# A change to a kernel

A Trainium2 kernel in Tile for eight cores. Each change is traced through the code before it is run; then its result is given, and at the end why.

## The inputs

From the reference program:

~~~python
kernel_name = 'mk_prb_d2_jaxref_r8_932597'
~~~

The reference program's inputs, by name, type and shape, before any split over the cores:

~~~text
L0_attn_x: bfloat16 [2, 1024, 512]
L0_attn_Wq: bfloat16 [512, 512]
L0_attn_bq: bfloat16 [512]
L0_attn_Wk: bfloat16 [512, 16]
L0_attn_bk: bfloat16 [16]
L0_attn_Wv: bfloat16 [512, 16]
L0_attn_bv: bfloat16 [16]
L0_attn_Wo: bfloat16 [512, 512]
L0_attn_bo: bfloat16 [512]
L0_ffn_w_gate_up: bfloat16 [2752, 512]
L0_ffn_w_down: bfloat16 [512, 1376]
L1_attn_Wq: bfloat16 [512, 512]
L1_attn_Wk: bfloat16 [512, 128]
L1_attn_Wv: bfloat16 [512, 128]
L1_attn_Wo: bfloat16 [512, 512]
L1_ffn_W_base: bfloat16 [512, 512]
L1_ffn_b_base: bfloat16 [512]
L1_ffn_W_router: bfloat16 [8, 512]
L1_ffn_lora_A: bfloat16 [8, 16, 512]
L1_ffn_lora_B: bfloat16 [8, 512, 16]
~~~

## The kernel

This version passes the check below. Parts that the changes do not touch are left out, as marked.

~~~python
import numpy as np
from concourse import bass, mybir
BF = mybir.dt.bfloat16
F32 = mybir.dt.float32
U32 = mybir.dt.uint32
ACT = mybir.ActivationFunctionType
OP = mybir.AluOpType
EPS = 1e-5
WGU = 4 * 344
WMI = 4 * 81
WDN = 12 * 64
WLB = 64
WTOT = WGU + WMI + WDN + WLB
OM = WGU
OD = WGU + WMI
OL = WGU + WMI + WDN
KV0 = 256 + 34
KV1 = 128 + 136
def input_shard_spec():
    s = ("core_a", "core_b", "hbm")
    return {
        "L0_ffn_w_gate_up": (s, None),
        "L0_ffn_w_down": (s, None),
        "L1_ffn_W_base": (s, None),
        "L1_ffn_W_router": (s, None),
        "L1_ffn_lora_A": (s, None, None),
        "L1_ffn_lora_B": (None, s, None),
    }
def _rope_tables():
    inv = 1.0 / 10000.0 ** (np.arange(0, 16, 2, dtype=np.float32) / np.float32(16))
    ang = np.arange(1024, dtype=np.float32)[:, None] * inv[None, :].astype(np.float32)
    cos, sin = np.cos(ang).astype(np.float32), np.sin(ang).astype(np.float32)
    r = np.arange(128)
    pair = (r % 16) // 2
    c = cos[:, pair].T
    s = sin[:, pair].T * np.where(r % 2 == 0, 1.0, -1.0)[:, None]
    both = np.stack([c, s]).astype(np.float32)
    return np.ascontiguousarray(both.reshape(2, 128, 8, 128).transpose(2, 1, 0, 3))
def _perm():
    p = np.zeros((128, 128), np.float32)
    r = np.arange(128)
    p[r, r ^ 1] = 1.0
    return p
def _fallback_tables():
    q = 128.0 * np.arange(8, dtype=np.float32)[:, None, None] + np.arange(128, dtype=np.float32)[None, :, None]
    rel = q - 128.0 * np.arange(8, dtype=np.float32)[None, None, :]
    return np.ascontiguousarray(rel), np.tile(np.arange(128, dtype=np.float32), (128, 1))
def _core_table():
    t = np.zeros((8, 128, 8), np.float32)
    r = np.arange(128)
    for pid in range(8):
        j = pid % 4
        for k in range(1, 4):
            t[pid, :, k - 1] = 1.0 if (j + k) % 4 > j else 0.0
            t[pid, :, k + 2] = 1.0 - t[pid, 0, k - 1]
        t[pid, :, 6] = (r // 16) % 2 == 0
        t[pid, :, 7] = (r // 16) % 2 == 1
    return t
def kernel(tc, ins, outs):
# ... lines 60 to 64 left out
    with ExitStack() as es:
# ... lines 66 to 71 left out
        psM = es.enter_context(tc.psum_pool(name="psM", bufs=2))
        def T(name, shape, dt=BF):
            return pool.tile(list(shape), dt, name=name)
# ... lines 75 to 95 left out
        def bcast(k, dst, src):
            cc.remote_dma_broadcast_einops(dst, src, remote_sem=sems[k], repeat="R p f -> S p R f")
            cc.wait_inc(sems[k], 16, acquire=[dst])
# ... lines 99 to 104 left out
        es.enter_context(tc.manual_schedule())
        inv = T("inv", [128, 256])
        nc.vector.memset(inv[:], 1.0 / 128.0)
        warm = T("warm", [128, 512])
        nc.vector.memset(warm[:], 0.5)
        wps = psS3.tile([128, 1536], F32, name="s3")
        for n in range(11):
            nc.tensor.matmul(wps[:, 512 * (n % 3) : 512 * (n % 3) + 512], lhsT=inv[:, 0:128], rhs=warm[:], start=True, stop=True)
        xs = [T("xB", [128, 512]), T("xA", [128, 512])]
        for c in range(2):
            nc.sync.dma_start(out=xs[c][:], in_=x[bass.ds(offs[c], 128), :])
        def ld(name, shape, src, eng=None, dt=BF):
            t = T(name, shape, dt)
            (eng or nc.sync).dma_start(out=t[:], in_=src)
            return t
        def row(name, src, n, eng=None):
            return ld(name, [128, n], src[:].unsqueeze(0).to_broadcast([128, n]), eng)
# ... lines 122 to 174 left out
        nc.gpsimd.affine_select(
            out=ident[:], in_=ident[:], pattern=[[-1, 128]], compare_op=OP.not_equal, fill=1.0, base=0, channel_multiplier=1
        )
        tri = T("tri", [128, 512])
        nc.gpsimd.memset(tri[:], 0.0)
        nc.gpsimd.affine_select(
            out=tri[:].rearrange("p (c n) -> p c n", n=128), in_=tri[:].rearrange("p (c n) -> p c n", n=128),
            pattern=[[0, 4], [1, 128]], compare_op=OP.is_ge, fill=-1.0e30, base=0, channel_multiplier=-1,
        )
        pv = nc.vector.partition_id()
# ... lines 185 to 202 left out
        def misc(shape, dt=F32):
            return psM.tile(shape, dt, name="misc")
        def ln_stats(src):
            st = work.tile([128, 6], F32, name="bnst")
            nc.vector.bn_stats(st[:], src)
            mv = work.tile([128, 2], F32, name="bnmv")
            nc.vector.bn_aggr(mv[:], st[:])
            ve = work.tile([128, 1], F32, name="bnve")
            nc.vector.tensor_scalar(out=ve[:], in0=mv[:, 1:2], scalar1=EPS, scalar2=None, op0=OP.add)
            rs = work.tile([128, 1], F32, name="bnrs")
            nc.gpsimd.tensor_tensor(out=rs[:], in0=ve[:], in1=mhalf[:], op=OP.pow)
            return mv, rs
        def ln_apply(src, mr):
            xn = work.tile([128, 512], BF, name="xn")
            nc.vector.tensor_scalar(
                out=xn[:], in0=src, scalar1=mr[0][:, 0:1], scalar2=mr[1][:, 0:1], op0=OP.subtract, op1=OP.mult
            )
            return xn
        def ln_T(xn, tp):
            for k in range(4):
                nc.tensor.transpose(tp[:, k, :], xn[:, 128 * k : 128 * k + 128], ident[:])
        xnT = T("xnT", [128, 4, 2, 128])
        Q0 = [T("Q0B", [128, 2, 4, 128]), T("Q0A", [128, 2, 4, 128])]
        kvp = psA.tile([128, 512], F32, name="acc")
        def k0():
            xa = [xnT[:, k].rearrange("p c n -> p (c n)") for k in range(4)]
            for k in range(4):
                nc.tensor.matmul(kvp[:, 0:256], lhsT=wkr[:, k], rhs=xa[k], start=(k == 0), stop=False)
            nc.tensor.matmul(kvp[:, 0:256], lhsT=bkr[:], rhs=inv[:], start=False, stop=True)
        def v0():
            for c in range(2):
                for k in range(4):
                    nc.tensor.matmul(
                        kvp[:, 256 + 16 * c : 272 + 16 * c], lhsT=xnT[:, k, c], rhs=wv[:, k], start=(k == 0), stop=False,
                        skip_group_check=True,
                    )
                nc.tensor.matmul(
                    kvp[:, 256 + 16 * c : 272 + 16 * c], lhsT=inv[:, 0:128], rhs=bv[:], start=False, stop=True, skip_group_check=True
                )
            nc.vector.tensor_copy(kvs0[:, 0:256], kvp[:, 0:256])
# ... lines 243 to 245 left out
        def q0_mm(c, qp, ct, o=0):
            for k in range(4):
                nc.tensor.matmul(qp[:, ct - o, :], lhsT=wq[:, k, 128 * ct : 128 * ct + 128], rhs=xnT[:, k, c], start=(k == 0), stop=False)
            nc.tensor.matmul(qp[:, ct - o, :], lhsT=bq[:, 128 * ct : 128 * ct + 128], rhs=inv[:, 0:128], start=False, stop=True)
        def q0_ev(c, qp):
            for a in range(2):
                nc.vector.tensor_scalar(
                    out=Q0[c][:, a], in0=qp[:], scalar1=ctab[:, 6 + a : 7 + a], scalar2=None, op0=OP.mult
                )
# ... lines 255 to 260 left out
        gps = [psS3.tile([128, 688], BF, name="s3"), psS2.tile([128, 688], BF, name="s2")]
        def wt_gu(kk):
            tp = gps[kk][:].rearrange("p (a b) -> p a b", a=2)
            for kl in range(2):
                k = 2 * kk + kl
                for t, sz in ((0, 128), (1, 128), (2, 88)):
                    nc.tensor.transpose(
                        tp[:, kl, 128 * t : 128 * t + sz], st_gu[0:sz, t, 128 * k : 128 * k + 128], ident[0:sz, 0:sz]
                    )
            nc.scalar.activation(wsend[:, 688 * kk : 688 * kk + 688], gps[kk][:], ACT.Copy)
        def wt_m():
            tp = misc([128, 4, 82], BF)
            for k in range(4):
                nc.tensor.transpose(tp[:, k, 0:81], st_m[:, 128 * k : 128 * k + 128], ident[0:81, 0:81])
            nc.vector.tensor_copy(wsendm[:, 0:WMI].rearrange("p (k c) -> p k c", k=4), tp[:, :, 0:81])
        def wt_dn():
            box = {}
            def part(h):
                if h == 0:
                    box["tp"] = misc([128, 4, 3, 64], BF)
                tp = box["tp"]
                for r in (2 * h, 2 * h + 1):
                    for t, sz in ((0, 128), (1, 128), (2, 88)):
                        i0 = 344 * r + 128 * t
                        nc.tensor.transpose(tp[0:sz, r, t, :], st_dn[:, i0 : i0 + sz], ident[0:64, 0:64])
                if h == 1:
                    dst = wsendd[:].rearrange("p (r t c) -> p r t c", r=4, t=3)
                    nc.vector.tensor_scalar(out=dst[:, :, 0:2, :], in0=tp[:, :, 0:2, :], scalar1=0.5, scalar2=None, op0=OP.mult)
                    nc.vector.tensor_scalar(out=dst[0:88, :, 2, :], in0=tp[0:88, :, 2, :], scalar1=0.5, scalar2=None, op0=OP.mult)
                    bcast(8, every_d[:], wsendd[:])
            return [lambda: part(0), lambda: part(1)]
        def wt_lb():
            tp = misc([128, 64], BF)
            nc.tensor.transpose(tp[:], st_lb[:].rearrange("p e r -> p (e r)"), ident[0:64, 0:64])
            nc.vector.tensor_copy(wsendm[:, WMI : WMI + WLB], tp[:])
            bcast(9, every_m[:], wsendm[:])
        mrB = ln_stats(xs[0][:])
        mrA = ln_stats(xs[1][:])
        xnB = ln_apply(xs[0][:], mrB)
        xnA = ln_apply(xs[1][:], mrA)
        wt_gu(0)
        bcast(1, every_g0[:], wsend[:, 0:344])
        tps = [misc([128, 4, 128], BF) for _ in range(2)]
        ln_T(xnB, tps[0])
        nc.vector.tensor_copy(xnT[:, :, 0, :], tps[0][:])
        ln_T(xnA, tps[1])
        nc.vector.tensor_copy(xnT[:, :, 1, :], tps[1][:])
        wt_gu(1)
        k0()
        v0()
        bcast(0, every_kv0[:], kvs0[:])
        qpB = [misc([128, 2, 128]) for _ in range(2)]
        for ct in range(4):
            q0_mm(0, qpB[ct // 2], ct, 2 * (ct // 2))
        nc.scalar.activation(Q0[0][:, 0, 0:2], qpB[0][:], ACT.Copy, scale=ctab[:, 6:7])
        nc.vector.tensor_scalar(out=Q0[0][:, 0, 2:4], in0=qpB[1][:], scalar1=ctab[:, 6:7], scalar2=None, op0=OP.mult)
        for h in range(2):
            nc.vector.tensor_scalar(
                out=Q0[0][:, 1, 2 * h : 2 * h + 2], in0=qpB[h][:], scalar1=ctab[:, 7:8], scalar2=None, op0=OP.mult
            )
        bcast(7, every_g1[:], wsend[:, 344:1376])
        def gu_w(R, t, sz, k):
            if k == 0:
                return every_g0[:, R, 128 * t : 128 * t + sz]
            return every_g1[:, R, 344 * (k - 1) + 128 * t : 344 * (k - 1) + 128 * t + sz]
        def mi_w(k, c0, c1):
            return every_m[:, :, 81 * k + c0 : 81 * k + c1]
        hT = T("hT", [128, 12, 2, 128])
        def ffn_tile(idx):
            R, t = idx // 3, idx % 3
            sz = 88 if t == 2 else 128
            box = {}
            def mm(u):
                fp = misc([128, 256])
                for k in range(4):
                    nc.tensor.matmul(
                        fp[0:sz], lhsT=gu_w(R + 4 * u, t, sz, k), rhs=xnT[:, k].rearrange("p c n -> p (c n)"),
                        start=(k == 0), stop=(k == 3),
                    )
                return fp
            def p0():
                g = mm(0)
                th = work.tile([128, 256], F32, name="th")
                nc.scalar.activation(th[0:sz], g[0:sz], ACT.Tanh, scale=0.5)
                box["g"], box["th"] = g, th
            def p1():
                g, th = box["g"], box["th"]
                t1 = work.tile([128, 256], F32, name="t1")
                nc.vector.scalar_tensor_tensor(out=t1[0:sz], in0=th[0:sz], scalar=1.0, in1=g[0:sz], op0=OP.add, op1=OP.mult)
                u = mm(1)
                nc.vector.tensor_tensor(out=hT[0:sz, idx].rearrange("p c n -> p (c n)"), in0=t1[0:sz], in1=u[0:sz], op=OP.mult)
            return [p0, p1]
        okt = T("okt", [128, 12, 16], F32)
        nc.gpsimd.memset(okt[:], 1.0)
        nphase = [0]
        class Stream:
            def __init__(self):
                self.q = []
                self.cols = 0
                self.slot = 0
                self.lag = []
                self.fill = []
                self.ncap = 0
                self.warm = {}
                self.pre = None
            def cap(self):
                return 1536 if self.ncap % 2 == 0 else 1024
            def tile(self):
                if self.pre is None:
                    if self.cap() == 1536:
                        self.pre = psS3.tile([128, 1536], F32, name="s3")
                    else:
                        self.pre = psS2.tile([128, 1024], F32, name="s2")
                return self.pre
            def prewarm(self, k):
                t = self.tile()
                for _ in range(k):
                    nc.tensor.matmul(t[:, 0:512], lhsT=inv[:, 0:128], rhs=warm[:], start=True, stop=True)
            def add(self, u):
                self.q.append(u)
                self.cols += u["cols"]
                if self.cols >= self.cap():
                    self.emit()
            def emit(self):
                if not self.q:
                    return
                us, n, cap = self.q, self.cols, self.cap()
                self.q, self.cols = [], 0
                s = self.tile()
                self.pre = None
                self.ncap += 1
                for _ in range(self.warm.get(self.slot, 0)):
                    nc.tensor.matmul(s[:, 0:512], lhsT=inv[:, 0:128], rhs=warm[:], start=True, stop=True)
                o = 0
                for u in us:
                    i = u["i"]
                    nc.tensor.matmul(
                        s[:, o : o + u["cols"]], lhsT=u["k"]()[32 * i : 32 * i + 32, :], rhs=u["q"]()[32 * i : 32 * i + 32],
                        start=(o % 512 == 0), stop=True, tile_position=(32 * i, 0), skip_group_check=True,
                    )
                    u["o"] = o
                    o += u["cols"]
                o = 0
                while o < len(us):
                    if us[o].get("mask"):
                        e = o
                        while e < len(us) and us[e].get("mask") and us[e]["o"] // 512 == us[o]["o"] // 512:
                            e += 1
                        a0, a1 = us[o]["o"], us[e - 1]["o"] + us[e - 1]["cols"]
                        nc.tensor.matmul(
                            s[:, a0:a1], lhsT=ident[:], rhs=tri[:, 0 : a1 - a0], start=False, stop=True, skip_group_check=True
                        )
                        o = e
                    else:
                        o += 1
                p = ppool.tile([128, 1536], BF, name="p")
                nc.scalar.activation(p[:, 0:n], s[:, 0:n], ACT.Exp, scale=0.25)
                self.lag.append((us, p))
                if len(self.lag) > 2:
                    self.flush()
                self.run_fill()
                self.slot += 1
            def later(self, k, f):
                self.fill.append((self.slot + k, f))
            def run_fill(self):
                self.fill.sort(key=lambda e: e[0])
                while self.fill and self.fill[0][0] <= self.slot:
                    self.fill.pop(0)[1]()
            def flush(self):
                us, p = self.lag.pop(0)
                for u in us:
                    for acc, dst, v in u["av"]:
                        t = acc.get()
                        acc["left"] -= 1
                        for n in range(u["cols"] // 128):
                            nc.tensor.matmul(
                                dst(t, u["h"] + n), lhsT=p[:, u["o"] + 128 * n : u["o"] + 128 * n + 128], rhs=v(u["i"], u["a"]),
                                start=(acc["first"] and n == 0), stop=(acc["left"] == 0 and n == u["cols"] // 128 - 1),
                                skip_group_check=True,
                            )
                        acc["first"] = False
                    for acc, dst, v in u["av"]:
                        for (lft, fn) in list(acc["ends"]):
                            if acc["left"] <= lft:
                                acc["ends"].remove((lft, fn))
                                fn(acc.get())
            def drain(self):
                self.emit()
                while self.lag:
                    self.flush()
                    self.slot += 1
                    self.run_fill()
                while self.fill:
                    self.fill.pop(0)[1]()
        class Acc(dict):
            def __init__(self, left):
                super().__init__(left=left, first=True, ends=[], t=None)
            def get(self):
                if self["t"] is None:
                    self["t"] = psA.tile([128, 16, 17], F32, name="acc")
                return self["t"]
        def dst_h(t, h):
            return t[:, h, :]
        def dst_a(t, h):
            return t[:, 2 * h + 1, :]
        def dst_2(t, h):
            return t[:].rearrange("p h d -> p (h d)")[:, 34 * h : 34 * h + 34]
        st = Stream()
        def normalize(acc, dst, ni, ncol):
            nh = ni * ncol
            r = work.tile([128, 16], F32, name="rden")
            nc.vector.reciprocal(r[:, 0:nh], acc[:, :, 16])
            nc.vector.tensor_tensor(
                out=dst, in0=acc[:, :, 0:16].rearrange("p (i c) d -> p i c d", c=ncol),
                in1=r[:, 0:nh].rearrange("p (i c) -> p i c", c=ncol).unsqueeze(3).to_broadcast([128, ni, ncol, 16]), op=OP.mult,
            )
            nc.vector.tensor_tensor(out=okt[:, nphase[0], 0:nh], in0=acc[:, :, 16], in1=r[:, 0:nh], op=OP.max)
            nphase[0] += 1
        def acc_out(t):
            u = work.tile([128, 16, 17], F32, name="accS")
            nc.vector.tensor_copy(u[:], t[:])
            return u
        kvl0 = T("kvl0", [128, 3, KV0])
        def recv_kv0(t):
            nc.vector.tensor_copy(kvl0[:, t - 1, :], every_kv0[:, bass.ds(partner[t], 1), :].rearrange("p o f -> p (o f)"))
        o0 = [T("o0B", [128, 512]), T("o0A", [128, 512])]
        def phase0(c, a, on_end):
            acc = Acc(32)
            def end(t):
                if (c, a) != (1, 1):
                    t = acc_out(t)
                normalize(t, o0[c][:, 256 * a : 256 * a + 256].rearrange("p (c i d) -> p i c d", c=4, i=4), 4, 4)
                on_end(c, a)
            acc["ends"].append((0, end))
            for t in range(4):
                src = kvs0[:] if t == 0 else kvl0[:, t - 1]
                for cc_ in range(2):
                    for i in range(4):
                        st.add({
                            "i": i, "a": a, "cols": 512, "h": 4 * i,
                            "k": lambda src=src, cc_=cc_: src[:, 128 * cc_ : 128 * cc_ + 128],
                            "q": lambda: Q0[c][:, a].rearrange("p c n -> p (c n)"),
                            "av": [(acc, dst_h, lambda i, a, src=src, cc_=cc_: src[:, 256 + 17 * cc_ : 273 + 17 * cc_])],
                        })
            st.emit()
        xn1T = T("xn1T", [128, 4, 2, 128])
        x1 = [T("x1B", [128, 512], F32), T("x1A", [128, 512], F32)]
        Q1 = T("Q1", [128, 2, 2, 4, 128])
        wq1 = T("wq1", [128, 4, 4, 128])
        perm = T("perm", [128, 128])
        zt = [None, None]
        def prep_w1():
            nc.gpsimd.tensor_tensor(out=x1[0][:], in0=xs[0][:], in1=bo[:], op=OP.add)
            nc.gpsimd.tensor_copy(perm[:], permf[:])
            vq = wq1r[:].rearrange("p k (g c d) -> p k c g d", g=8, c=4)
            for k in range(4):
                for ct in range(4):
                    nc.gpsimd.tensor_copy(wq1[:, k, ct].rearrange("p (g d) -> p g d", g=8), vq[:, k, ct])
        def z_begin(c):
            zt[c] = misc([128, 512])
            if c == 1:
                nc.tensor.matmul(zt[c][:], lhsT=ident[:], rhs=xs[c][:], start=True, stop=False)
                nc.tensor.matmul(zt[c][:], lhsT=inv[:, 0:128], rhs=bo[:], start=False, stop=False)
        def z_down(c, k0_, k1_):
            for k in range(k0_, k1_):
                sz = 88 if k % 3 == 2 else 128
                nc.tensor.matmul(
                    zt[c][:], lhsT=hT[0:sz, k, c], rhs=every_d[0:sz, :, 64 * k : 64 * k + 64],
                    start=(c == 0 and k == 0), stop=False,
                )
        oTs = {}
        def z_T(c, a):
            tp = misc([128, 2, 128], BF)
            for k in range(2):
                nc.tensor.transpose(tp[:, k, :], o0[c][:, 256 * a + 128 * k : 256 * a + 128 * k + 128], ident[:])
            if (c, a) not in oTs:
                oTs[c, a] = T(f"oT{c}{a}", [128, 2, 128])
            nc.vector.tensor_copy(oTs[c, a][:], tp[:])
        def z_wo(c, a):
            for k in range(2):
                nc.tensor.matmul(zt[c][:], lhsT=oTs[c, a][:, k], rhs=wo0[:, 2 * a + k], start=False, stop=(a == 1 and k == 1))
        xn1 = {}
        mrs = {}
        def post0_ln0(c):
            if c == 0:
                nc.vector.tensor_tensor(out=x1[c][:], in0=zt[c][:], in1=x1[c][:], op=OP.add)
            mrs[c] = ln_stats(x1[c][:] if c == 0 else zt[c][:])
            if c == 1:
                nc.scalar.activation(x1[c][:], zt[c][:], ACT.Copy)
        def post0_ln1(c):
            xn1[c] = ln_apply(x1[c][:], mrs[c])
        def post0_T(c):
            tp = misc([128, 4, 128], BF)
            ln_T(xn1[c], tp)
            nc.vector.tensor_copy(xn1T[:, :, c, :], tp[:])
        def rope_begin(pa, c, n, name):
            ab = []
            for t in range(2):
                u = work.tile([128, n, 128], BF, name=f"rp{t}{name}")
                nc.vector.tensor_tensor(out=u[:], in0=pa, in1=rope[c][:, t : t + 1, :].to_broadcast([128, n, 128]), op=OP.mult)
                ab.append(u)
            return ab
        def rope_end(ab, rt):
            nc.tensor.matmul(rt, lhsT=ident[:], rhs=ab[0][:], start=True, stop=False, skip_group_check=True)
            nc.tensor.matmul(rt, lhsT=perm[:], rhs=ab[1][:], start=False, stop=True, skip_group_check=True)
            return rt
        bx = {}
        def post0_k(c):
            kp = misc([128, 2, 128])
            for k in range(4):
                nc.tensor.matmul(kp[:, 0, :], lhsT=wk1[:, k], rhs=xn1T[:, k, c], start=(k == 0), stop=(k == 3))
            bx["k", c] = rope_begin(kp[:, 0:1, :], c, 1, "k"), kp[:, 0:1, :]
            bx["v", c] = kp
        def post0_v(c):
            kp = bx["v", c]
            for k in range(4):
                nc.tensor.matmul(kp[:, 1, :], lhsT=xn1T[:, k, c], rhs=wv1[:, k], start=(k == 0), stop=(k == 3), skip_group_check=True)
            nc.vector.tensor_copy(
                kv1s[c][:, 128:264].rearrange("p (g d) -> p g d", d=17)[:, :, 0:16], kp[:, 1].rearrange("p (g d) -> p g d", d=16)
            )
        def post0_kv0(c):
            post0_k(c)
            post0_v(c)
        def post0_kv1(c, send=True):
            rt = rope_end(*bx["k", c])
            if c == 1:
                nc.scalar.activation(kv1s[c][:, 0:128].unsqueeze(1), rt, ACT.Copy)
            else:
                nc.vector.tensor_copy(kv1s[c][:, 0:128].unsqueeze(1), rt)
            if send:
                bcast(2 + c, every_kv1[:, c], kv1s[c][:])
        def post0_q0(c, h):
            qp = misc([128, 2, 128])
            for cl in range(2):
                for k in range(4):
                    nc.tensor.matmul(qp[:, cl, :], lhsT=wq1[:, k, 2 * h + cl], rhs=xn1T[:, k, c], start=(k == 0), stop=(k == 3))
            bx["q", c, h] = rope_begin(qp[:], c, 2, f"q{h}"), qp[:]
        def post0_q1(c, h, act=False, aa=(0, 1)):
            rt = bx["q", c, h][1]
            if aa[0] == 0:
                rope_end(*bx["q", c, h])
            for a in aa:
                dst = Q1[:, c, a, 2 * h : 2 * h + 2]
                if act:
                    nc.scalar.activation(dst, rt, ACT.Copy, scale=ctab[:, 6 + a : 7 + a])
                else:
                    nc.vector.tensor_scalar(out=dst, in0=rt, scalar1=ctab[:, 6 + a : 7 + a], scalar2=None, op0=OP.mult)
        def post0_x1(c):
            nc.gpsimd.tensor_tensor(out=x1[c][:], in0=x1[c][:], in1=bb[:], op=OP.add)
        loraA = T("loraA", [128, 4, 8, 16])
        def prep_lora():
            for k in range(4):
                nc.gpsimd.tensor_copy(loraA[:, k], mi_w(k, 64, 80))
        def ffn1(c):
            bxf = {}
            def s0():
                lp = misc([128, 8])
                for k in range(4):
                    nc.tensor.matmul(lp[:], lhsT=xn1T[:, k, c], rhs=mi_w(k, 80, 81).rearrange("p r o -> p (r o)"), start=(k == 0), stop=(k == 3))
                lg = work.tile([128, 8], F32, name="lg")
                nc.vector.tensor_copy(lg[:], lp[:])
                m8 = work.tile([128, 8], F32, name="m8")
                i8 = work.tile([128, 8], U32, name="i8")
                nc.vector.max_with_indices(m8[:], i8[:], lg[:])
                fi = work.tile([128, 2], F32, name="fi")
                nc.vector.tensor_copy(fi[:], i8[:, 0:2])
                dl = work.tile([128, 1], F32, name="dl")
                nc.vector.tensor_tensor(out=dl[:], in0=m8[:, 1:2], in1=m8[:, 0:1], op=OP.subtract)
                ee = work.tile([128, 1], F32, name="ee")
                nc.scalar.activation(ee[:], dl[:], ACT.Exp)
                bxf["fi"], bxf["ee"] = fi, ee
            def s1():
                fi, ee = bxf["fi"], bxf["ee"]
                den = work.tile([128, 1], F32, name="den")
                nc.vector.tensor_scalar(out=den[:], in0=ee[:], scalar1=1.0, scalar2=0.5, op0=OP.add, op1=OP.mult)
                w0 = work.tile([128, 1], F32, name="w0")
                nc.vector.reciprocal(w0[:], den[:])
                w1 = work.tile([128, 1], F32, name="w1")
                nc.vector.tensor_tensor(out=w1[:], in0=w0[:], in1=ee[:], op=OP.mult)
                s0_ = work.tile([128, 8], F32, name="s0")
                nc.vector.tensor_scalar(out=s0_[:], in0=iota8[:], scalar1=fi[:, 0:1], scalar2=w0[:, 0:1], op0=OP.is_equal, op1=OP.mult)
                s1_ = work.tile([128, 8], F32, name="s1")
                nc.vector.tensor_scalar(out=s1_[:], in0=iota8[:], scalar1=fi[:, 1:2], scalar2=w1[:, 0:1], op0=OP.is_equal, op1=OP.mult)
                we = work.tile([128, 8], BF, name="we")
                nc.vector.tensor_tensor(out=we[:], in0=s0_[:], in1=s1_[:], op=OP.add)
                wr = work.tile([128, 8, 16], BF, name="wr")
                nc.vector.tensor_copy(wr[:], we[:].unsqueeze(2).to_broadcast([128, 8, 16]))
                bxf["wr"] = wr
            def s2():
                hp = misc([128, 2, 128])
                nc.tensor.matmul(hp[:, 0, :], lhsT=bxf["wr"][:].rearrange("p e r -> p (e r)"), rhs=ident[:], start=True, stop=True)
                for k in range(4):
                    nc.tensor.matmul(hp[:, 1, :], lhsT=loraA[:, k].rearrange("p e r -> p (e r)"), rhs=xn1T[:, k, c], start=(k == 0), stop=(k == 3))
                wT = work.tile([128, 128], F32, name="wT")
                nc.vector.tensor_copy(wT[:], hp[:, 0, :])
                hs = work.tile([128, 128], BF, name="hs")
                nc.vector.tensor_tensor(out=hs[:], in0=hp[:, 1, :], in1=wT[:], op=OP.mult)
                bxf["hs"] = hs
            def s3(k0_, k1_):
                if k0_ == 0:
                    bxf["z"] = misc([128, 512])
                z = bxf["z"]
                for k in range(k0_, k1_):
                    nc.tensor.matmul(z[:], lhsT=xn1T[:, k, c], rhs=mi_w(k, 0, 64), start=(k == 0), stop=False)
                if k1_ == 4:
                    nc.tensor.matmul(z[:], lhsT=bxf["hs"][:], rhs=every_m[:, :, WMI : WMI + WLB], start=False, stop=True)
                    nc.vector.tensor_tensor(out=x1[c][:], in0=z[:], in1=x1[c][:], op=OP.add)
            return [s0, s1, s2, lambda: s3(0, 2), lambda: s3(2, 4)]
        KVP = T("KVP", [128, 3, KV1])
        KS = T("KS", [128, 3, 128])
        VS = T("VS", [128, 3, 8, 2, 17])
        QS = T("QS", [128, 3, 2, 4, 128])
        ev1 = every_kv1[:].rearrange("p c r f -> p (c r) f")
        def recv_cross(t):
            src = every_kv1[:, 0][:, bass.ds(partner[t], 1), :].rearrange("p o f -> p (o f)")
            nc.vector.tensor_copy(KVP[:, t - 1], src)
        def recv_sel(t):
            src = ev1[:, bass.ds(isel[t], 1), :].rearrange("p o f -> p (o f)")
            nc.vector.tensor_copy(KS[:, t - 1], src[:, 0:128])
            for a in range(2):
                m = ctab[:, t - 1 : t] if a else ctab[:, t + 2 : t + 3]
                nc.vector.tensor_scalar(out=VS[:, t - 1, :, a], in0=src[:, 128:264].rearrange("p (g d) -> p g d", d=17), scalar1=m, scalar2=None, op0=OP.mult)
        def recv_q(t, a, h):
            nc.vector.tensor_copy(
                QS[:, t - 1, a, 2 * h : 2 * h + 2].rearrange("p c n -> p (c n)"),
                Q1[:, bass.ds(qsel[t], 1), a, 2 * h : 2 * h + 2].rearrange("p o c n -> p (o c n)"),
            )
        def vg(t):
            return lambda i, a: t[:, 17 * (2 * i + a) : 17 * (2 * i + a) + 17]
        O1 = T("O1", [128, 2, 4, 128])
        o1 = [O1[:, 0], O1[:, 1]]
        pB = T("pB", [128, 2, 16, 17], F32)
        dq = []
        def diagB(a):
            acc = Acc(4)
            acc["ends"].append((0, lambda t: nc.scalar.activation(pB[:, a], t[:], ACT.Copy)))
            for i in range(4):
                dq.append({
                    "i": i, "a": a, "cols": 512, "h": 4 * i, "mask": True,
                    "k": lambda: kv1s[0][:, 0:128], "q": lambda: Q1[:, 0, a].rearrange("p c n -> p (c n)"),
                    "av": [(acc, dst_h, vg(kv1s[0][:, 128:264]))],
                })
        def job(kind, t=0):
            if kind == "diagA":
                return kv1s[1][:, 0:128], Q1[:, 1], dst_a, vg(kv1s[1][:, 128:264]), True
            if kind == "own":
                return kv1s[0][:, 0:128], Q1[:, 1], dst_a, vg(kv1s[0][:, 128:264]), False
            if kind == "cross":
                return KVP[:, t - 1, 0:128], Q1[:, 1], dst_a, vg(KVP[:, t - 1, 128:264]), False
            return KS[:, t - 1], QS[:, t - 1], dst_2, lambda i, a: VS[:, t - 1, 2 * i + a].rearrange("p s d -> p (s d)"), False
        okf = T("okf", [128, 12, 16])
        ok9 = T("ok9", [128, 9], F32)
        okr = T("okr", [128, 1], F32)
        def flag_early():
            nc.vector.tensor_scalar(out=okf[:], in0=okt[:], scalar1=1.0e20, scalar2=None, op0=OP.is_le)
            nc.vector.tensor_reduce(out=ok9[:, 8:9], in_=okf[:], op=OP.min, axis=mybir.AxisListType.XY)
        def flip(ap, d):
            dims = [list(v) for v in ap.ap]
            off = ap.offset + dims[d][0] * (dims[d][1] - 1)
            dims[d][0] = -dims[d][0]
            return bass.AP(tensor=ap.tensor, offset=off, ap=dims)
        def flag_late(dst):
            nc.vector.tensor_scalar(out=ok9[:, 0:8], in0=okt[:, 11, 0:8], scalar1=1.0e20, scalar2=None, op0=OP.is_le)
            nc.vector.tensor_reduce(out=okr[:], in_=ok9[:], op=OP.min, axis=mybir.AxisListType.X)
            nc.vector.tensor_copy(dst, okr[:].to_broadcast([128, 2]))
        def phase1(ph, order, on_end):
            a, ch = ph // 2, ph % 2
            jobs = [job(*o) for o in order]
            total = 4 * len(jobs)
            acc = Acc(total)
            seq = [j[2] is dst_2 for pr in range(0, len(jobs), 2) for _ in range(4) for j in jobs[pr : pr + 2]]
            lastB = max(n for n, v in enumerate(seq) if v) + 1
            pBv = pB[:, a].rearrange("p (i c) d -> p i c d", c=4)[:, :, 2 * ch : 2 * ch + 2, :]
            def sec(t, s_):
                return t[:].rearrange("p (h s) d -> p h s d", s=2)[:, :, s_]
            def addB(out, t):
                nc.vector.tensor_tensor(
                    out=out.rearrange("p (i c) d -> p i c d", c=2), in0=sec(t, 0).rearrange("p (i c) d -> p i c d", c=2), in1=pBv, op=OP.add
                )
            def fin(t):
                t = acc_out(t)
                addB(sec(t, 0), t)
                r = work.tile([128, 16], F32, name="rden")
                nc.vector.reciprocal(r[:], t[:, :, 16])
                for s_ in range(2):
                    nc.vector.tensor_tensor(
                        out=O1[:, s_, ph].rearrange("p (h d) -> p h d", d=16), in0=sec(t, s_)[:, :, 0:16],
                        in1=r[:].rearrange("p (h s) -> p h s", s=2)[:, :, s_].unsqueeze(2).to_broadcast([128, 8, 16]), op=OP.mult,
                    )
                nc.vector.tensor_tensor(out=okt[:, nphase[0]], in0=t[:, :, 16], in1=r[:], op=OP.max)
                nphase[0] += 1
                on_end(2, ph)
            def finB(t):
                u = work.tile([128, 8, 17], F32, name="accB")
                addB(u[:], t)
                normalize(u[:], o1[0][:, ph].rearrange("p (i c d) -> p i c d", i=4, c=2), 4, 2)
                flag_early()
                on_end(0, ph)
            def finA(t):
                nphase[0] = 11
                normalize(sec(t, 1), o1[1][:, ph].rearrange("p (i c d) -> p i c d", i=4, c=2), 4, 2)
                on_end(1, ph)
            acc["ends"] += [(0, fin)] if ph < 3 else [(total - lastB, finB), (0, finA)]
            for pr in range(0, len(jobs), 2):
                for i in range(4):
                    for ks, q, dst, v, diag in jobs[pr : pr + 2]:
                        st.add({
                            "i": i, "a": a, "cols": 256, "h": 2 * i, "mask": diag,
                            "k": lambda ks=ks: ks, "q": lambda q=q: q[:, a, 2 * ch : 2 * ch + 2].rearrange("p c n -> p (c n)"),
                            "av": [(acc, dst, v)],
                        })
            st.emit()
# ... lines 773 to 775 left out
        def o1_T(c, ph):
            tp = misc([128, 128], BF)
            nc.tensor.transpose(tp[:], o1[c][:, ph], ident[:])
            nc.vector.tensor_copy(o1T[c][:, ph], tp[:])
        def o1_T2(ph):
            tp = misc([128, 2, 128], BF)
            for c in range(2):
                nc.tensor.transpose(tp[:, c], o1[c][:, ph], ident[:])
            nc.vector.tensor_copy(O1T[:, :, ph], tp[:])
        zl = [None, None]
        def z1_pre(c):
            zl[c] = misc([128, 512])
            for ph in range(3):
                nc.tensor.matmul(
                    zl[c][:], lhsT=o1T[c][:, ph], rhs=wo1[:, ph], start=(ph == 0), stop=False, skip_group_check=True,
                )
        def post1(c):
            z = zl[c]
            if c == 0:
                nc.tensor.matmul(z[:], lhsT=o1T[c][:, 3], rhs=wo1[:, 3], start=False, stop=True, skip_group_check=True)
                y = work.tile([128, 512], BF, name="yB")
                nc.vector.tensor_tensor(out=y[:], in0=z[:], in1=x1[c][:], op=OP.add)
# ... lines 798 to 801 left out
            for h in range(2):
                n0, n1 = 256 * h, 256 * h + 256
                nc.tensor.matmul(z[:, n0:n1], lhsT=o1T[c][:, 3], rhs=wo1[:, 3, n0:n1], start=False, stop=(h == 1), skip_group_check=True)
            ys = [work.tile([128, 258], BF, name="yA") for _ in range(2)]
            flag_late(ys[1][:, 256:258])
# ... lines 807 to 817 left out
        def any_bad():
            nc.vector.tensor_reduce(out=okr[:], in_=every_yA[1][:, :, 256], op=OP.min, axis=mybir.AxisListType.X)
            cnt = misc([1, 1])
            nc.tensor.matmul(cnt[:], lhsT=okr[:], rhs=mhalf[:], start=True, stop=True)
            nc.vector.tensor_scalar(out=badi[:], in0=cnt[:], scalar1=-63.75, scalar2=None, op0=OP.is_ge)
            return nc.values_load(badi[0:1, 0:1], min_val=0, max_val=1)
        def safe_head(i, q, kk, vv, mask, dst, first, last, flip):
            s = psS3.tile([128, 1536], F32, name="s3") if flip else psS2.tile([128, 1024], F32, name="s2")
            for h in range(2):
                sl = slice(512 * h, 512 * h + 512)
                nc.tensor.matmul(s[:, sl], lhsT=q[32 * i : 32 * i + 32], rhs=kk(h, i), start=True, stop=True, tile_position=(32 * i, 0))
                if mask is not None:
                    nc.tensor.matmul(s[:, sl], lhsT=ident[:], rhs=mask[:, sl], start=False, stop=True, skip_group_check=True)
            mx = work.tile([128, 1], F32, name="bnve")
            nc.vector.tensor_reduce(out=mx[:], in_=s[:, 0:1024], op=OP.max, axis=mybir.AxisListType.X)
            nm = work.tile([128, 1], F32, name="bnrs")
            nc.vector.tensor_scalar(out=nm[:], in0=mx[:], scalar1=-0.25, scalar2=None, op0=OP.mult)
            p = ppool.tile([128, 1536], BF, name="p")
            nc.scalar.activation(p[:, 0:1024], s[:, 0:1024], ACT.Exp, scale=0.25, bias=nm[:])
            tp = misc([128, 8, 128], BF)
            for m in range(8):
                nc.tensor.transpose(tp[:, m], p[:, 128 * m : 128 * m + 128], ident[:])
            pt = ppool.tile([128, 1536], BF, name="p")
            nc.vector.tensor_copy(pt[:, 0:1024].rearrange("p (m n) -> p m n", n=128), tp[:])
            for m in range(8):
                nc.tensor.matmul(
                    dst, lhsT=pt[:, 128 * m : 128 * m + 128], rhs=vv(m), start=(first and m == 0), stop=(last and m == 7),
                    skip_group_check=True,
                )
        def safe_norm(t, dst, c0, c1):
            v = t[:].rearrange("p (i c) d -> p i c d", c=4)[:, :, c0:c1]
            n = c1 - c0
            r = work.tile([128, 16], F32, name="rden")
            rv = r[:, 0 : 4 * n].rearrange("p (i c) -> p i c", c=n)
            nc.vector.reciprocal(rv, v[:, :, :, 16])
            nc.vector.tensor_tensor(
                out=dst, in0=v[:, :, :, 0:16], in1=rv.unsqueeze(3).to_broadcast([128, 4, n, 16]), op=OP.mult
            )
        def rerun():
            sx = nc.dram_tensor("safe_x1", (16, 128, 512), F32)
            sn = nc.dram_tensor("safe_xn", (16, 128, 512), BF)
            sq = nc.dram_tensor("safe_q", (16, 128, 1024), BF)
            sk = nc.dram_tensor("safe_kv", (16, 128, KV1), BF)
            def row2(ap):
                return ap.rearrange("o p f -> p (o f)")
# ... lines 863 to 865 left out
            def tiles_of(r):
                return [r + (r & 4), (r & 4) * 2 + 7 - (r & 3)]
            with tc.For_i(0, 8, 1) as r:
# ... lines 869 to 873 left out
                for c in range(2):
                    xn = ln_apply(xs[c][:], ln_stats(xs[c][:]))
                    tp = misc([128, 4, 128], BF)
                    ln_T(xn, tp)
                    nc.vector.tensor_copy(xnT[:, :, c, :], tp[:])
                nc.vector.tensor_copy(kb0, every_kv0[:, bass.ds(r & 4, 4), :])
                for c in range(2):
                    qp = misc([128, 4, 128])
                    for ct in range(4):
                        q0_mm(c, qp, ct)
                    q0_ev(c, qp)
                    for a in range(2):
                        t = psA.tile([128, 16, 17], F32, name="acc")
# ... lines 887 to 920 left out
            with tc.For_i(0, 8, 1) as r:
# ... lines 922 to 928 left out
                for c in range(2):
                    rel = work.tile([128, 8], F32, name="lg")
# ... lines 931 to 936 left out
                    for a in range(2):
                        t = psA.tile([128, 16, 17], F32, name="acc")
# ... lines 939 to 952 left out
                    z = zl[c]
                    nc.tensor.matmul(z[:], lhsT=o1T[c][:, 3], rhs=wo1[:, 3], start=False, stop=True, skip_group_check=True)
                    y = work.tile([128, 512], BF, name="yB")
                    nc.vector.tensor_tensor(out=y[:], in0=z[:], in1=x1[c][:], op=OP.add)
                    nc.sync.dma_start(out=ob[bass.ds(tl[c] * 128, 128), :], in_=y[:])
        def at(n, f):
            st.fill.append((n, f))
        def seq(n, fs, step=1):
            for m, f in enumerate(fs):
                at(n + m * step, f)
# ... lines 963 to 966 left out
        def q0A(h):
            if h == 0:
                qbox["q"] = misc([128, 4, 128])
            q0_mm(1, qbox["q"], 2 * h)
            q0_mm(1, qbox["q"], 2 * h + 1)
            if h == 1:
                q0_ev(1, qbox["q"])
        at(2, lambda: q0A(0))
        at(3, lambda: q0A(1))
        seq(4, wt_dn() + [wt_m, wt_lb])
        F0 = 7
        for idx in range(12):
            seq(F0 + 2 * idx, ffn_tile(idx))
        at(14, prep_w1)
        at(26, prep_lora)
        Z0 = F0 + 24
        at(Z0 - 2, lambda: z_T(0, 0))
        at(Z0 - 1, lambda: z_T(0, 1))
        at(Z0, lambda: z_begin(0))
        for r in range(6):
            at(Z0 + r, lambda r=r: z_down(0, 2 * r, 2 * r + 2))
        at(Z0 + 5, lambda: z_wo(0, 0))
        at(Z0 + 6, lambda: z_wo(0, 1))
        at(Z0 + 6, lambda: post0_ln0(0))
        at(Z0 + 7, lambda: post0_ln1(0))
        at(Z0 + 7, lambda: post0_x1(0))
        at(Z0 + 9, lambda: post0_T(0))
        at(Z0 + 11, lambda: post0_kv0(0))
        at(Z0 + 12, lambda: post0_q0(0, 0))
        at(Z0 + 13, lambda: post0_kv1(0))
        at(Z0 + 14, lambda: post0_q1(0, 0))
        at(Z0 + 14, lambda: post0_q0(0, 1))
        at(Z0 + 16, lambda: post0_q1(0, 1))
        at(Z0 + 15, lambda: z_begin(1))
        for r in range(6):
            at(Z0 + 15 + r, lambda r=r: z_down(1, 2 * r, 2 * r + 2))
        at(Z0 + 17, lambda: z_T(1, 0))
        at(Z0 + 19, lambda: z_wo(1, 0))
        for t in range(1, 4):
            at(Z0 + 16 + t, lambda t=t: recv_cross(t))
        def on_end0(c, a):
            pass
        for n in (0, 1, 4, 5, 6):
            st.warm[n] = 2 - n % 2
        for n in (Z0 + 7, Z0 + 8, Z0 + 9, Z0 + 10):
            st.warm[n] = 2 - n % 2
        st.warm[Z0 + 13] = 1
        for c in range(2):
            for a in range(2):
                phase0(c, a, on_end0)
        diagB(0)
        diagB(1)
        st.flush()
        st.flush()
        for u in dq[0:3]:
            st.add(u)
        z_T(1, 1)
        st.prewarm(2)
        z_wo(1, 1)
        post0_ln0(1)
        for u in dq[3:5]:
            st.add(u)
        for u in dq[5:8]:
            st.add(u)
        post0_ln1(1)
        post0_T(1)
        st.prewarm(2)
        post0_q0(1, 0)
        post0_k(1)
        us, p = st.lag.pop(0)
        st.lag = [(us[:1], p), (us[1:], p)] + st.lag
        post0_q1(1, 0, True, (0,))
        st.flush()
        post0_v(1)
        post0_kv1(1)
        post0_x1(1)
        def on_end1(c, ph):
            if ph < 3:
                st.later(2, lambda: o1_T2(ph))
                if ph == 2:
                    st.later(3, lambda: z1_pre(0))
            elif c == 0:
                st.later(1, lambda: o1_T(0, 3))
                st.later(1, lambda: z1_pre(1))
                st.later(2, lambda: post1(0))
            else:
                while st.fill:
                    st.fill.pop(0)[1]()
                o1_T(1, 3)
                post1(1)
        base = st.slot
        for t in range(1, 4):
            at(base + 1, lambda t=t: recv_q(t, 0, 0))
            at(base + 6, lambda t=t: recv_q(t, 0, 1))
            at(base + 8, lambda t=t: recv_q(t, 1, 0))
            at(base + 9, lambda t=t: recv_q(t, 1, 1))
        at(base, lambda: post0_q1(1, 0, False, (1,)))
        at(base + 1, lambda: post0_q0(1, 1))
        at(base + 3, lambda: post0_q1(1, 1))
        for t in range(1, 4):
            at(base + 2, lambda t=t: recv_sel(t))
        for n0, c in ((base + 4, 0), (base + 11, 1)):
            for dn, f in zip((0, 1, 3, 4, 5), ffn1(c)):
                at(n0 + dn, f)
        A1 = [("own",)] + [("cross", t) for t in (1, 2, 3)]
        V1 = [("var", t) for t in (1, 2, 3)]
        for n in range(base, base + 26):
            st.warm[n] = 1 + (n - base + st.ncap + 1) % 2
        for n in (base + 8, base + 9, base + 15, base + 16):
            st.warm[n] = 0
        st.warm[base + 1] -= 1
        for ph in range(3):
            phase1(ph, A1 + [("diagA",)] + V1, on_end1)
        phase1(3, V1 + A1 + [("diagA",)], on_end1)
        st.drain()
        with tc.If(any_bad() != 0):
            rerun()
~~~

## The check

Each version is built for the chip and then run in the instruction-level simulator with its race detector on. The run must end, and the outputs must be finite and agree with the reference within bounds. A version can fail by a data race, a semaphore race, a deadlock, NaN or inf, wrong values, a read of memory that it has not written, or a refusal by the build. The simulator fills memory that was never written with NaN and refuses most reads of bytes that still belong to an earlier tile. Tile gives a tile its slot at its first write; tiles of one tag take their slots in the order in which the code first writes them, while other ready work may be reordered; a deadlock over slots is found when the kernel is built.

## Change 1, to the kernel above

~~~diff
--- before.py
+++ after.py
@@ -362,6 +362,7 @@
                 self.fill = []
                 self.ncap = 0
                 self.warm = {}
+                self.warm2 = {}
                 self.pre = None
             def cap(self):
                 return 1536 if self.ncap % 2 == 0 else 1024
@@ -419,6 +420,9 @@
                 if len(self.lag) > 2:
                     self.flush()
                 self.run_fill()
+                for _ in range(self.warm2.get(self.slot, 0)):
+                    d = misc([128, 512])
+                    nc.tensor.matmul(d[:, 0:400], lhsT=inv[:, 0:128], rhs=warm[:, 0:400], start=True, stop=True)
                 self.slot += 1
             def later(self, k, f):
                 self.fill.append((self.slot + k, f))
@@ -626,11 +630,11 @@
                 nc.vector.tensor_copy(fi[:], i8[:, 0:2])
                 dl = work.tile([128, 1], F32, name="dl")
                 nc.vector.tensor_tensor(out=dl[:], in0=m8[:, 1:2], in1=m8[:, 0:1], op=OP.subtract)
+                bxf["fi"], bxf["dl"] = fi, dl
+            def s1():
+                fi = bxf["fi"]
                 ee = work.tile([128, 1], F32, name="ee")
-                nc.scalar.activation(ee[:], dl[:], ACT.Exp)
-                bxf["fi"], bxf["ee"] = fi, ee
-            def s1():
-                fi, ee = bxf["fi"], bxf["ee"]
+                nc.scalar.activation(ee[:], bxf["dl"][:], ACT.Exp)
                 den = work.tile([128, 1], F32, name="den")
                 nc.vector.tensor_scalar(out=den[:], in0=ee[:], scalar1=1.0, scalar2=0.5, op0=OP.add, op1=OP.mult)
                 w0 = work.tile([128, 1], F32, name="w0")
@@ -1070,11 +1074,11 @@
                 at(n0 + dn, f)
         A1 = [("own",)] + [("cross", t) for t in (1, 2, 3)]
         V1 = [("var", t) for t in (1, 2, 3)]
-        for n in range(base, base + 26):
-            st.warm[n] = 1 + (n - base + st.ncap + 1) % 2
+        for n in range(base, base + 28):
+            st.warm2[n] = 1 + (n - base + st.ncap + 1) % 2
         for n in (base + 8, base + 9, base + 15, base + 16):
-            st.warm[n] = 0
-        st.warm[base + 1] -= 1
+            st.warm2[n] = 0
+        st.warm2[base + 1] = 0
         for ph in range(3):
             phase1(ph, A1 + [("diagA",)] + V1, on_end1)
         phase1(3, V1 + A1 + [("diagA",)], on_end1)
~~~

### Trace

1. Diff, in order.
 - Hunk 1: `self.warm2 = {}`, a host dict.
 - Hunk 2, in `emit`: after `run_fill()`, `warm2[slot]` times, a new `misc([128, 512])` tile (pool psM, tag "misc", `bufs=2`, one 2 KiB bank) and one matmul into `d[:, 0:400]`.
 - Hunk 3, in `ffn1`: the `ee` tile and its Exp move from `s0` to `s1`; `bxf` carries `dl` in place of `ee`.
 - Hunk 4: from base on, `warm` (dummies into the score tile) gives way to `warm2`, for base..base+27 rather than base..base+25. Zeros stand at base+1, +8, +9, +15, +16.

2. Hunk 1 is set in `__init__` before any `emit`, and slots below base read 0 through `.get`. Nothing changes there.

3. Is the new matmul legal? `lhsT=inv[:, 0:128]` and `rhs=warm[:, 0:400]` are bf16 in SBUF, both memset at the top. The output is fp32, 400 columns = 1600 bytes, within one bank. The Trainium skill's PSUM page limits one matmul to one bank, so this holds. Nothing reads `d`; `wps` is likewise written and never read. The operand rules are met.

4. Does dropping the dummies from the score tile leave scores uninitialised? Each bank's first unit has `start=(o % 512 == 0)`. With 256-column units, o = 0, 512 and 1024 start banks; at 256 the bits are clear after that start, so the second unit overwrites. The mask then accumulates over written columns. `activation(p[:, 0:n], s[:, 0:n])` reads only covered columns. The removed dummies carried no data.

5. Hunk 3: `s0` sets `bxf["dl"]` one slot before `s1` reads it (base+4 to +5, base+11 to +12). Tag "dl" is written once per `ffn1` call, seven slots apart. `ee` is written in `s1` before `den` and `w1` read it. The dependence is the same, only later.

6. Slot numbers are needed next. A `phase0` call has 32 units of 512 columns and caps of 3 and 2 units. Starting at even ncap: twelve emits give 30, a last one gives 2, so 13. Starting at odd ncap: 2,3,... gives 30 in twelve, then 2, again 13. Four calls give slots 0..51 and ncap 52. `dq[0:3]`, `dq[3:5]`, `dq[5:8]` emit at slots 52, 53, 54. Hence base = 55 and ncap = 55.
 - `warm2` is `1 + (n - 55 + 56) % 2`: 1 at even offsets, 2 at odd ones, apart from the zeros.

7. `phase1` has 32 units of 256 columns with caps of 4 and 6. Phase 0: 4,6,4,6,4,6,2 is 7 emits, slots 55..61. Phase 1: 62..68. Phase 2: 69..75. Phase 3 starts even: 6,4,6,4,6,4,2 in slots 76..82. That makes 28 slots, matching the new range. Lag is 2 on entry: the two flushes empty it, slots 52..54 leave two, and the split plus `st.flush()` leaves two again. Emit n therefore flushes slot n-2.

8. How many misc tiles are still live when each `d` is first written?
 - base: `post0_q1(1, 0, False, (1,))` is the last use of qp and runs before `d`; kp ended in `post0_kv1(1)`. `d` merely waits for finished work.
 - base+1: `post0_q0(1, 1)` holds qp until base+3; zero dummies here. At base+2, qp plus one `d` makes two. At base+3 `post0_q1(1, 1)` precedes the dummies.
 - base+4, +7, +11, +14: `lp` and `hp` end within their own fill.
 - base+8 to +9 and +15 to +16: `z` is held; zero dummies.
 - base+10, +17, +24: `o1_T2` opens and ends its tile.
 Through base+24 at most one tile is held beneath a dummy.

9. The tail. Phase 2's last slot, 75, is flushed at 77, so `st.later(3, lambda: z1_pre(0))` lands at 80 = base+25. There `zl[0] = misc(...)` is written and stays open: its group has `stop=False` and is finished only by `post1(0)`. The two dummies at base+25 rotate through the other slot, each ending at its matmul. This slot works.

10. When does `finB` fire? The phase 3 order is v1,v2 (units 0..7), then v3,own alternating (8..15). The last B unit is 14, so `lastB` = 15 and the threshold is 32 - 15 = 17. Units per slot are 6, 10, 16 cumulatively, so unit 14 is in slot 78, flushed by emit 80. `on_end1(0, 3)` then runs with `st.slot` = 80 and queues `o1_T(0, 3)` and `z1_pre(1)` for 81, `post1(0)` for 82.

11. Slot 81 = base+26. `run_fill` runs `o1_T(0, 3)`, whose tile takes the slot beside `zl[0]` and ends with its copy. Then `z1_pre(1)` writes `zl[1]` into that slot and leaves it open. Both misc slots now hold unfinished accumulations. Next comes `for _ in range(self.warm2.get(self.slot, 0))` with `warm2[81]` = 1 + (26 + 56) % 2 = 1. Its `d` is a third live tile with `bufs=2`.

12. Can either slot be freed first? `zl[0]` still needs `nc.tensor.matmul(z[:], lhsT=o1T[c][:, 3], ...)` and the `y` add of `post1(0)`, in slot 82. `zl[1]` needs `post1(1)`, later still. Both are traced after `d`, and the matmuls are on the same engine. Under `tc.manual_schedule()` with the written order, `d` waits for a release that depends on matmuls queued behind it. In the old code no misc tile was opened between `z1_pre(1)` and `post1(0)`, and the old range ended at base+25.

13. Could reordering rescue it? `post1(0)`'s matmul opens no misc tile, so a scheduler free to move it ahead of `d` would release `zl[0]`. The manual schedule speaks against that, but this is the one uncertainty. Part of `post1` is left out; its c == 0 matmul and add are visible and suffice here.

14. base+27: `post1(0)` comes before two dummies, with only `zl[1]` held, so that slot would work.

15. Weighing: operands, scores and routing hold. The fault is the dummy at base+26, written while `zl[0]` and `zl[1]` occupy both slots of tag "misc" and their finishing matmuls come later. The expected first failure is a slot deadlock found when the kernel is built.

Verdict before the run: it deadlocks (chance of passing: 12 in 100).

### Result

The version deadlocked.

~~~text
concourse.bass_interp.DeadlockException: Deadlock detected!
Tile misc_2435 (needed by I-2436, InstMatmult from kernel.py::425) is waiting for a slot of tag 'misc' (without tag= or offset=, a tile's tag is its name) of pool 'psM' (bufs=2); all of that tag's slots are held by misc_2403, misc_2431.
If the tiles on a line above must be live at the same time, raise bufs= for their tag or give some of them another tag.
Core 0, ins I-2438, InstMatmult from kernel.py::398 deadlocked waiting for instruction I-2436, InstMatmult from kernel.py::425 to start in instruction I-2438
Core 0, ins I-2439, InstMatmult from kernel.py::398 deadlocked waiting for instruction I-2438, InstMatmult from kernel.py::398 to start in instruction I-2439
Core 0, ins I-2440, InstMatmult from kernel.py::411 deadlocked waiting for instruction I-2439, InstMatmult from kernel.py::398 to start in instruction I-2440
Core 0, ins I-2440, InstMatmult from kernel.py::411 deadlocked waiting for instruction I-2438, InstMatmult from kernel.py::398 to start in instruction I-2440
Core 0, ins I-2442, InstActivation from kernel.py::418 deadlocked waiting for instruction I-2440, InstMatmult from kernel.py::411 to complete in instruction I-2442
Core 0, ins I-2442, InstActivation from kernel.py::418 deadlocked waiting for instruction I-2438, InstMatmult from kernel.py::398 to complete in instruction I-2442
Core 0, ins I-2443, InstMatmult from kernel.py::440 deadlocked waiting for instruction I-2440, InstMatmult from kernel.py::411 to start in instruction I-2443
Core 0, ins I-2444, InstMatmult from kernel.py::440 deadlocked waiting for instruction I-2443, InstMatmult from kernel.py::440 to start in instruction I-2444
Core 0, ins I-2445, InstMatmult from kernel.py::440 deadlocked waiting for instruction I-2444, InstMatmult from kernel.py::440 to start in instruction I-2445
Core 0, ins I-2445, InstMatmult from kernel.py::440 deadlocked waiting for instruction I-2443, InstMatmult from /opt
~~~

## Trying a fix

Steps 11 and 12 found this fault: misc_2435, needed by I-2436 at line 425, is the `d` of base+26; the holders misc_2403 and misc_2431 are `zl[0]` and `zl[1]`. That slot needs a zero count; other dummies find a free slot, and `bufs=3` would need another PSUM bank.

~~~diff
--- before.py
+++ after.py
@@ -1077,5 +1077,5 @@
         for n in range(base, base + 28):
             st.warm2[n] = 1 + (n - base + st.ncap + 1) % 2
-        for n in (base + 8, base + 9, base + 15, base + 16):
+        for n in (base + 8, base + 9, base + 15, base + 16, base + 26):
             st.warm2[n] = 0
         st.warm2[base + 1] = 0
~~~

With `warm2[base + 26]` at 0, no misc tile opens between `z1_pre(1)` and the matmul of `post1(0)`. At base+27 `post1(0)` comes first, so two dummies can use the slot that `zl[0]` leaves while `zl[1]` stays open. `o1_T(1, 3)` later takes that slot too. The remaining risk is a miscounted slot or a misc tile in a left-out line of `post1`; both look small, since the message's instruction numbers fit the count. Chance of passing: 90 in 100.

The patched version passed the check.

The run confirms that the dummy of base+26 was the fault and that the two dummies of base+27 find a slot, as the forecast expected; the patched version was not run on a chip. The patch cures the fault and adds no order. It gives up one filler matmul, in base+26, and keeps the rest of the change. Hunk 3 passed only together with the others. No other printed place needs mending.

## Why change 1 failed

The rule comes from the message: a new tile waits while all slots of its tag are held, here by two accumulations whose finishing matmuls come later on the same engine. In the passing kernel the dummies went into the score tile itself, and no "misc" tile was opened between `z1_pre(1)` and `post1(0)`.

On a chip. The build stops while the instructions are being ordered, so no program exists and nothing reaches a chip.

The trace in hindsight. The forecast of the trace was right. Steps 9 to 12 decided it, and they hold: the slot numbers, the threshold of 17 and the single dummy at base+26 all stand when recounted. The message shows one dummy and then a slot with two score matmuls, as the final emit of two units requires.

Step 13's doubt is settled: nothing moved the finishing matmul ahead of the dummy. Step 14's two dummies at base+27 were not reached by the failing build; the patched version keeps them and passed, as that step expected. The visible lines of `post1` sufficed to predict the deadlock; that its left-out lines open no tile in the way was borne out by the passing run.

To carry over. When filler matmuls are moved from a tile already in use to a fresh tile of a shared PSUM tag, count at each filler of the schedule, the tail included, how many tiles of that tag are still open with a last use that can come only after the filler. That count must stay below `bufs`, because the filler needs a slot of its own.
